# A change to a kernel

A Trainium2 kernel in raw Bass. Each change is traced through the code before it is run; then its result is given, and at the end why.

## The inputs

The reference program's inputs, by name, type and shape:

~~~text
x: float32 [8, 1024, 128]
adj: int32 [1024, 1024]
L0_gnn_Wq: float32 [128, 128]
L0_gnn_bq: float32 [128]
L0_gnn_Wk: float32 [128, 128]
L0_gnn_bk: float32 [128]
L0_gnn_Wv: float32 [128, 128]
L0_gnn_bv: float32 [128]
L0_gnn_Wo: float32 [128, 128]
L0_gnn_bo: float32 [128]
L0_gnn_gamma: float32 [128]
L0_gnn_beta: float32 [128]
L0_ffn_Wg: float32 [128, 8]
L0_ffn_bg: float32 [8]
L0_ffn_bias: float32 [8]
L0_ffn_W1: float32 [8, 128, 256]
L0_ffn_b1: float32 [8, 256]
L0_ffn_W2: float32 [8, 256, 128]
L0_ffn_b2: float32 [8, 128]
~~~

## The kernel

This version passes the check below. Parts that the changes do not touch are left out, as marked.

~~~python
from contextlib import ExitStack
import numpy as np
import concourse.bass as bass
from concourse import mybir
F32 = mybir.dt.float32
F32R = mybir.dt.float32r
BF16 = mybir.dt.bfloat16
I32 = mybir.dt.int32
ALU = mybir.AluOpType
ACT = mybir.ActivationFunctionType
AX = mybir.AxisListType
P = 128
B, N, D = 8, 1024, 128
H = 4
DH = D // H
TB = N // P
TILES = B * TB
QC = 512
NQ = N // QC
G = NQ * TB
E, HID = 8, 256
HC = HID // P
CH = B * N // QC
TC = QC // P
EPS = 1e-5
LOW = float(np.exp(np.float32(-10.0)))
HIGH = float(np.exp(np.float32(10.0)))
QK_PIECES = ((0, 0), (1, 0), (1, 1), (0, 1))
EXP_LN_SET = "natural_log_exp_and_others"
SCALE = float(DH) ** -0.5
STACK_DMAS = 2 * H * 4
STQ_DMAS = H * 4
ADDS = G - NQ
def adds_to(g):
    return g - g // TB
def build(nc, t):
    ctx = ExitStack()
    with ctx:
        def sb(name, shape, dt=F32, where=ctx):
            return where.enter_context(nc.sbuf_tensor(name, shape, dt))
        def sem(name):
            return ctx.enter_context(nc.semaphore(name))
        ident = sb("ident", [P, P])
        identb = sb("identb", [P, P], BF16)
        ones = sb("ones", [P, P])
        xall = sb("xall", [P, TILES, D])
        neghalf = sb("neghalf", [P, TILES])
# ... lines 48 to 50 left out
        wg = sb("wg", [P, E])
        gbias = sb("gbias", [P, E])
        gbias2 = sb("gbias2", [P, E])
        att = ExitStack()
        stack = [[sb(f"stack_{n}{i}", [P, H, N], F32R, att) for n in "qk"] for i in range(2)]
        bound = sb("bound", [P, TB, N], F32, att)
        probs = [sb(f"probs{i}", [P, H, QC], F32, att) for i in range(2)]
        xn = sb("xn", [P, TB, D], F32, att)
        xnb = [sb(f"xnb{i}", [P, TB, D], F32, att) for i in range(2)]
        xT = sb("xT", [P, N], F32, att)
        parts = [[sb(f"part_{n}{s}", [P, N], F32R, att) for s in ("hi", "lo")] for n in "qk"]
# ... lines 62 to 82 left out
        x2T = sb("x2T", [P, CH, QC])
        x2s = sb("x2s", [P, 2, QC])
        x2 = sb("x2", [P, 2, TC, D])
        w1 = sb("w1", [P, E, HID])
        w2 = sb("w2", [P, E, HC, D])
        b1 = sb("b1", [P, E, HC])
        b2 = sb("b2", [1, E, D])
        hid = [sb(f"hid{i}", [P, HC, QC]) for i in range(2)]
        st3 = sb("st3", [P, 2, TC, 6])
        mv3 = sb("mv3", [P, 2, TC, 2])
        rstd3 = sb("rstd3", [P, 2, TC])
        shift3 = sb("shift3", [P, 2, TC])
        logit = sb("logit", [P, TILES, E])
        rank8 = sb("rank8", [P, E])
        eq = sb("eq", [P, TILES, E])
        one1 = sb("one1", [P, TILES, E])
        one2 = sb("one2", [P, TILES, E])
        top = sb("top", [P, 7, TILES])
        comb = sb("comb", [P, TILES, E])
        sc = [ctx.enter_context(nc.psum_tensor(f"scores{i}", [P, 2, QC], F32)) for i in range(2)]
        pctx = [ctx.enter_context(nc.psum_tensor(f"pctx{i}", [P, QC], F32)) for i in range(2)]
        pden = ctx.enter_context(nc.psum_tensor("pden", [P, QC], F32))
        misc = ctx.enter_context(nc.psum_tensor("misc", [P, QC], F32))
        mask_banks = [sc[i][:, k, :].bitcast(BF16) for i in range(2) for k in range(2)]
        s_x0, s_x, s_adj, s_w, s_fw = (sem(f"s_{n}_loaded") for n in ("x0", "x", "adj", "w", "fw"))
        s_stk = [sem(f"s_stack{i}") for i in range(2)]
        s_stq = [sem(f"s_stack_q_end{i}") for i in range(2)]
# ... lines 110 to 113 left out
        s_st1, s_r1, s_xn, s_xb = sem("s_stats1"), sem("s_rstd1"), sem("s_xn"), sem("s_xn_bo")
# ... lines 115 to 117 left out
        s_V, s_Ve = sem("s_v"), sem("s_v_copied")
        s_S, s_e, s_p, s_U = sem("s_scores"), sem("s_exp"), sem("s_probs"), sem("s_pctx")
        s_den, s_ln, s_R, s_pc, s_add = (sem(f"s_{n}") for n in ("pden", "lnden", "rden", "part_ctx", "ctxs"))
        s_O, s_res = sem("s_oproj"), sem("s_res")
        s_st2, s_r2, s_ln2, s_x1 = sem("s_stats2"), sem("s_rstd2"), sem("s_ln2"), sem("s_x1")
        s_c1, s_c2 = sem("s_aggr1"), sem("s_aggr2")
        s_c3, s_st3, s_r3, s_x2 = sem("s_aggr3"), sem("s_stats3"), sem("s_rstd3"), sem("s_x2")
        s_lg, s_k, s_r8, s_dst = sem("s_logits"), sem("s_top2_steps"), sem("s_rank8"), sem("s_phase2")
        s_x2T, s_x2Te, s_g, s_gd = sem("s_x2T"), sem("s_x2T_copied"), sem("s_gates"), sem("s_comb")
        s_d, s_d2 = sem("s_dlogit"), sem("s_edlogit")
        s_up, s_h, s_y, s_acc, s_o = (sem(f"s_{n}") for n in ("up", "hidden", "y", "acc", "out"))
        block = ctx.enter_context(nc.Block())
        def batches(eng, batch):
            batch(0, 0, 0)
            with eng.Fori(0, (B - 2) // 2) as i:
                batch(i * 2 + 1, i, 1)
                batch(i * 2 + 2, i + 1, 0)
            batch(B - 1, (B - 1) // 2, 1)
        first = lambda b: isinstance(b, int) and b == 0
        last = lambda b: isinstance(b, int) and b == B - 1
        def wait_apart(eng, semaphore, count):
            eng.wait_ge(semaphore, count)
            if not isinstance(count, int):
                eng.nop(nofuse=True)
        def chunks(eng, chunk):
            chunk(0, 0)
            chunk(1, 1)
            with eng.Fori(1, CH // 2) as i:
                chunk(i * 2, 0)
                chunk(i * 2 + 1, 1)
        @block.sync
        def _(sp):
# ... lines 150 to 171 left out
            def batch(b, half, par):
                if not last(b):
                    stacks(b + 1, half + (1 if par else 0), 1 - par)
            stacks(0, 0, 0)
            batches(sp, batch)
            sp.wait_ge(s_U, B * G)
            sp.wait_ge(s_x1, B * NQ)
            sp.wait_ge(s_res, B * NQ)
            sp.dma_start(w1[:, :, :], t["L0_ffn_W1"].rearrange("e d f -> d e f")).then_inc(s_fw, 16)
            sp.dma_start(w2[:, :, :, :], t["L0_ffn_W2"].rearrange("e (c p) d -> p e c d", p=P)).then_inc(s_fw, 16)
            sp.dma_start(b1[:, :, :], t["L0_ffn_b1"].rearrange("e (c p) -> p e c", p=P),
                         allow_slow_non_contiguous=True).then_inc(s_fw, 16)
            sp.dma_start(b2[:, :, :], t["L0_ffn_b2"].rearrange("(a e) d -> a e d", a=1)).then_inc(s_fw, 16)
            sp.dma_start(wg[:, :], t["L0_ffn_Wg"]).then_inc(s_fw, 16)
            sp.dma_start(gbias[:, :], t["L0_ffn_bg"].partition_broadcast(P)).then_inc(s_fw, 16)
            sp.dma_start(gbias2[:, :], t["L0_ffn_bias"].partition_broadcast(P)).then_inc(s_fw, 16)
            ov = t["out"].rearrange("b (n p) d -> p (b n) d", p=P)
            with sp.Fori(0, CH) as c:
                sp.wait_ge(s_acc, (c + 1) * (E * TC))
# ... lines 191 to 193 left out
        def _(pool):
# ... lines 195 to 253 left out
            def batch(b, half, par):
# ... lines 255 to 272 left out
            pool.wait_ge(s_x0, 16)
# ... lines 274 to 286 left out
            def norm3(c, j):
                pool.wait_ge(s_st3, c + 1)
                pool.tensor_tensor(rstd3[:, j, :], mv3[:, j, :, 1], neghalf[:, 0:TC], ALU.pow).then_inc(s_r3, 1)
                pool.wait_ge(s_r3, c * 2 + 1)
                pool.tensor_tensor(shift3[:, j, :], mv3[:, j, :, 0], rstd3[:, j, :], ALU.mult).then_inc(s_r3, 1)
            chunks(pool, norm3)
        @block.tensor
        def _(pe):
# ... lines 295 to 422 left out
            pe.wait_ge(s_fw, 7 * 16)
            def gates(c, j):
                pe.wait_ge(s_x2, c + 1)
                if not (isinstance(c, int) and c < 2):
                    pe.wait_ge(s_x2Te, c * 2 - 2)
                for n in range(TC):
                    q = pe.transpose(sc[j][:, 0, P * n:P * (n + 1)], x2[:, j, n, :], ident[:, :])
                q.then_inc(s_x2T, 1)
                pe.wait_ge(s_x2Te, c * 2 + 2)
                if not (isinstance(c, int) and c < 2):
                    pe.wait_ge(s_lg, c - 1)
                for n in range(TC):
                    q = pe.matmul(pctx[j][:, E * n:E * (n + 1)], x2s[:, j, P * n:P * (n + 1)], wg[:, :],
                                  start=True, stop=True)
                q.then_inc(s_g, 1)
            chunks(pe, gates)
            pe.wait_ge(s_gd, 1)
            def experts(c):
                for e in range(E + 1):
                    if e < E:
                        if not (isinstance(c, int) and e < 2):
                            pe.wait_ge(s_h, c * (E * HC) + max(e - 1, 0) * HC)
                        for k in range(HC):
                            q = pe.matmul(sc[e % 2][:, k, :], w1[:, e, P * k:P * (k + 1)],
                                          x2T[:, bass.ds(c, 1), :], start=True, stop=True)
                        q.then_inc(s_up, 1)
                    if e > 0:
                        f = e - 1
                        y, hd = pctx[f % 2], hid[f % 2]
                        pe.wait_ge(s_h, c * (E * HC) + e * HC)
                        if not (isinstance(c, int) and f < 2):
                            pe.wait_ge(s_acc, c * (E * TC) + max(f - 1, 0) * TC)
                        for n in range(TC):
                            for k in range(HC):
                                pe.matmul(y[:, P * n:P * (n + 1)], hd[:, k, P * n:P * (n + 1)],
                                          w2[:, f, k, :], start=(k == 0), stop=False)
                            q = pe.matmul(y[:, P * n:P * (n + 1)], ones[0:1, 0:P], b2[0:1, f, :],
                                          start=False, stop=True)
                        q.then_inc(s_y, 1)
            experts(0)
            with pe.Fori(1, CH) as c:
                experts(c)
        @block.scalar
        def _(act):
# ... lines 467 to 534 left out
            act.wait_ge(s_fw, 7 * 16)
            def evacuate(c, j):
                act.wait_ge(s_x2T, c + 1)
                if not (isinstance(c, int) and c < 2):
                    act.wait_ge(s_g, c - 1)
                act.activation(x2s[:, j, :], sc[j][:, 0, :], ACT.Copy).then_inc(s_x2Te, 1)
                act.activation(x2T[:, bass.ds(c, 1), :], sc[j][:, 0, :], ACT.Copy).then_inc(s_x2Te, 1)
                act.wait_ge(s_g, c + 1)
                act.activation(logit[:, bass.ds(c * TC, TC), :],
                               pctx[j][:, 0:TC * E].rearrange("p (n e) -> p n e", n=TC), ACT.Copy).then_inc(s_lg, 1)
            chunks(act, evacuate)
            act.wait_ge(s_d, 1)
            act.activation(top[:, 5, :], top[:, 4, :], ACT.Exp).then_inc(s_d2, 1)
            def relu(c):
                for e in range(E):
                    act.wait_ge(s_up, c * E + e + 1)
                    if not (isinstance(c, int) and e < 2):
                        act.wait_ge(s_y, c * E + max(e - 1, 0))
                    for k in range(HC):
                        act.activation(hid[e % 2][:, k, :], sc[e % 2][:, k, :], ACT.Relu,
                                       bias=b1[:, e, k:k + 1]).then_inc(s_h, 1)
            relu(0)
            with act.Fori(1, CH) as c:
                relu(c)
        @block.vector
        def _(dve):
# ... lines 561 to 574 left out
            def fixup(mv, done):
                dve.tensor_scalar(mv[:, :, 0], mv[:, :, 0], -1.0, None, ALU.mult)
                dve.tensor_scalar(mv[:, :, 1], mv[:, :, 1], EPS, None, ALU.add).then_inc(done, 1)
# ... lines 578 to 670 left out
            dve.wait_ge(s_x1, B * NQ)
            dve.wait_ge(s_fw, 7 * 16)
            def norm3(c, j):
                dve.wait_ge(s_r3, c * 2 + 2)
                if not (isinstance(c, int) and c < 2):
                    dve.wait_ge(s_x2T, c - 1)
                for n in range(TC):
                    q = dve.tensor_scalar(x2[:, j, n, :], xall[:, bass.ds(c * TC + n, 1), :], rstd3[:, j, n:n + 1],
                                          shift3[:, j, n:n + 1], ALU.mult, ALU.add)
                q.then_inc(s_x2, 1)
            def stats3(c, j):
                for n in range(TC):
                    q = dve.bn_stats(st3[:, j, n, :], xall[:, bass.ds(c * TC + n, 1), :])
                q.then_inc(s_c3, 1)
                wait_apart(dve, s_c3, c * 2 + 1)
                for n in range(TC):
                    q = dve.bn_aggr(mv3[:, j, n, :], st3[:, j, n, :])
                q.then_inc(s_c3, 1)
                dve.wait_ge(s_c3, c * 2 + 2)
                fixup(mv3[:, j, :, :], s_st3)
            def chunk3(c, j):
                stats3(c, j)
                if not (isinstance(c, int) and c == 0):
                    norm3(c - 1, 1 - j)
            chunks(dve, chunk3)
            norm3(CH - 1, 1)
            steps = [0]
            def step(q):
                steps[0] += 1
                q.then_inc(s_k, 1)
                dve.wait_ge(s_k, steps[0])
            def per_expert(ap):
                return ap.unsqueeze(2).to_broadcast([P, TILES, E])
            def per_tile(ap):
                return ap.unsqueeze(1).to_broadcast([P, TILES, E])
            for e in range(E):
                q = dve.memset(rank8[:, e:e + 1], float(E - e))
            dve.wait_ge(s_lg, CH)
            step(dve.tensor_tensor(logit[:, :, :], logit[:, :, :], per_tile(gbias[:, :]), ALU.add))
            step(dve.tensor_tensor(logit[:, :, :], logit[:, :, :], per_tile(gbias2[:, :]), ALU.add))
            for best, (value, rank, one) in enumerate(((0, 2, one1), (1, 3, one2))):
                step(dve.tensor_reduce(top[:, value, :], logit[:, :, :], axis=AX.X, op=ALU.max))
                step(dve.tensor_tensor(eq[:, :, :], logit[:, :, :], per_expert(top[:, value, :]), ALU.is_equal))
                step(dve.tensor_tensor(eq[:, :, :], eq[:, :, :], per_tile(rank8[:, :]), ALU.mult))
                step(dve.tensor_reduce(top[:, rank, :], eq[:, :, :], axis=AX.X, op=ALU.max))
                step(dve.tensor_tensor(one[:, :, :], per_tile(rank8[:, :]), per_expert(top[:, rank, :]), ALU.is_equal))
                if best == 0:
                    step(dve.scalar_tensor_tensor(out=logit[:, :, :], in0=one1[:, :, :], scalar=-3e38,
                                                  in1=logit[:, :, :], op0=ALU.mult, op1=ALU.add))
            dve.tensor_tensor(top[:, 4, :], top[:, 1, :], top[:, 0, :], ALU.subtract).then_inc(s_d, 1)
            dve.wait_ge(s_d2, 1)
            step(dve.tensor_scalar(top[:, 6, :], top[:, 5, :], 1.0, None, ALU.add))
            step(dve.reciprocal(top[:, 6, :], top[:, 6, :]))
            step(dve.tensor_tensor(top[:, 5, :], top[:, 5, :], top[:, 6, :], ALU.mult))
            step(dve.tensor_tensor(one1[:, :, :], one1[:, :, :], per_expert(top[:, 6, :]), ALU.mult))
            step(dve.tensor_tensor(one2[:, :, :], one2[:, :, :], per_expert(top[:, 5, :]), ALU.mult))
            dve.tensor_tensor(comb[:, :, :], one1[:, :, :], one2[:, :, :], ALU.add).then_inc(s_gd, 1)
            dve.wait_ge(s_gd, 1)
            with dve.Fori(0, CH) as c:
                for e in range(E):
                    dve.wait_ge(s_y, c * E + e + 1)
                    for n in range(TC):
                        if e:
                            dve.wait_ge(s_acc, c * (E * TC) + (e - 1) * TC + n + 1)
                        tile = xall[:, bass.ds(c * TC + n, 1), :]
                        dve.scalar_tensor_tensor(out=tile, in0=pctx[e % 2][:, P * n:P * (n + 1)],
                                                 scalar=comb[:, bass.ds(c * TC + n, 1), e], in1=tile,
                                                 op0=ALU.mult, op1=ALU.add).then_inc(s_acc, 1)
INPUTS = ["x", "adj"] + [f"L0_gnn_{n}" for n in ("Wq", "bq", "Wk", "bk", "Wv", "bv", "Wo", "bo", "gamma", "beta")] \
    + [f"L0_ffn_{n}" for n in ("Wg", "bg", "bias", "W1", "b1", "W2", "b2")]
def kernel(**inputs):
# ... lines 742 to 745 left out
    for name in INPUTS:
        a = np.ascontiguousarray(inputs[name])
        arrays[f"in_{name}"] = a
        tensors[name] = nc.dram_tensor(f"in_{name}", a.shape, mybir.dt.from_np(a.dtype), kind="ExternalInput").ap()
    tensors["out"] = nc.dram_tensor("out_dram", (B, N, D), F32, kind="ExternalOutput").ap()
# ... lines 751 to 754 left out
~~~

## The check

Each version is built for the chip and then run in the instruction-level simulator with its race detector on. The run must end, and the outputs must be finite and agree with the reference within bounds. A version can fail by a data race, a semaphore race, a deadlock, NaN or inf, wrong values, a read of memory that it has not written, or a refusal by the build. The simulator fills memory that was never written with NaN and refuses most reads of bytes that still belong to an earlier tile.

## Change 1, to the kernel above

~~~diff
--- before.py
+++ after.py
@@ -29,7 +29,10 @@
 EXP_LN_SET = "natural_log_exp_and_others"
 SCALE = float(DH) ** -0.5
 STACK_DMAS = 2 * H * 4
+FW_DMAS = 8
 STQ_DMAS = H * 4
+BEFORE_EXP = 13
+TOP_STEPS = 20
 ADDS = G - NQ
 def adds_to(g):
     return g - g // TB
@@ -51,14 +54,16 @@
         wg = sb("wg", [P, E])
         gbias = sb("gbias", [P, E])
         gbias2 = sb("gbias2", [P, E])
+        b1 = sb("b1", [P, E, HC])
         att = ExitStack()
-        stack = [[sb(f"stack_{n}{i}", [P, H, N], F32R, att) for n in "qk"] for i in range(2)]
+        stack = [[sb(f"stack_{n}{i}", [P, H, N], F32R, att) for n in "qk"] for i in range(1)]
+        parts = [[sb(f"part_{n}{s}", [P, N], F32R, att) for s in ("hi", "lo")] for n in "qk"]
+        xn = sb("xn", [P, TB, D], F32, att)
+        xT = sb("xT", [P, N], F32, att)
+        stack += [[sb(f"stack_{n}1", [P, H, N], F32R, att) for n in "qk"]]
         bound = sb("bound", [P, TB, N], F32, att)
         probs = [sb(f"probs{i}", [P, H, QC], F32, att) for i in range(2)]
-        xn = sb("xn", [P, TB, D], F32, att)
         xnb = [sb(f"xnb{i}", [P, TB, D], F32, att) for i in range(2)]
-        xT = sb("xT", [P, N], F32, att)
-        parts = [[sb(f"part_{n}{s}", [P, N], F32R, att) for s in ("hi", "lo")] for n in "qk"]
         v = [sb(f"v{i}", [P, TB, D], F32, att) for i in range(2)]
         lnden = sb("lnden", [P, QC], F32, att)
         rden = [sb(f"rden{i}", [P, QC], F32, att) for i in range(2)]
@@ -80,25 +85,36 @@
         adj_in = bound[:, :, :].bitcast(I32)
         adj01 = [p[:, :, :].bitcast(BF16) for p in probs]
         att.close()
-        x2T = sb("x2T", [P, CH, QC])
-        x2s = sb("x2s", [P, 2, QC])
-        x2 = sb("x2", [P, 2, TC, D])
-        w1 = sb("w1", [P, E, HID])
-        w2 = sb("w2", [P, E, HC, D])
-        b1 = sb("b1", [P, E, HC])
-        b2 = sb("b2", [1, E, D])
-        hid = [sb(f"hid{i}", [P, HC, QC]) for i in range(2)]
-        st3 = sb("st3", [P, 2, TC, 6])
-        mv3 = sb("mv3", [P, 2, TC, 2])
-        rstd3 = sb("rstd3", [P, 2, TC])
-        shift3 = sb("shift3", [P, 2, TC])
-        logit = sb("logit", [P, TILES, E])
+        w1 = [sb(f"w1_{part}", [P, E, HC, P], F32R) for part in ("hi", "lo")]
+        w2 = [sb(f"w2_{part}", [P, E, HC, D], F32R) for part in ("hi", "lo")]
+        b2 = [sb(f"b2_{part}", [2 * E, D], F32R) for part in ("hi", "lo")]
+        pick = sb("pick", [2 * E, E, P], F32R)
+        raw = ExitStack()
+        w1_raw = sb("w1_raw", [P, E, HC, P], F32, raw)
+        w2_raw = sb("w2_raw", [P, E, HC, D], F32, raw)
+        b2_raw = sb("b2_raw", [2 * E, D], F32, raw)
+        raw.close()
+        x2 = sb("x2", [P, TC, D])
+        x2s = sb("x2s", [P, QC])
+        x2p = [[sb(f"x2_{part}{i}", [P, QC], F32R) for part in ("hi", "lo")] for i in range(2)]
+        st3 = sb("st3", [P, TC, 6])
+        mv3 = sb("mv3", [P, TC, 2])
+        rstd3 = sb("rstd3", [P, TC])
+        shift3 = sb("shift3", [P, TC])
+        logit = sb("logit", [P, TC, E])
         rank8 = sb("rank8", [P, E])
-        eq = sb("eq", [P, TILES, E])
-        one1 = sb("one1", [P, TILES, E])
-        one2 = sb("one2", [P, TILES, E])
-        top = sb("top", [P, 7, TILES])
-        comb = sb("comb", [P, TILES, E])
+        eq = sb("eq", [P, TC, E])
+        one1 = sb("one1", [P, TC, E])
+        one2 = sb("one2", [P, TC, E])
+        top = sb("top", [P, 7, TC])
+        comb = sb("comb", [P, TC, E])
+        comb2 = sb("comb2", [P, TC, 2 * E])
+        combT = [sb(f"combT{i}", [2 * E, QC], F32R) for i in range(2)]
+        ysb = sb("ysb", [P, QC])
+        pick_raw = sb("pick_raw", [2 * E, E, P])
+        act_r = [sb(f"relu{i}", [P, HC, QC]) for i in range(2)]
+        act_m = [sb(f"weighted{i}", [P, HC, QC]) for i in range(2)]
+        hid = [[sb(f"hid_{part}{i}", [P, HC, QC], F32R) for part in ("hi", "lo")] for i in range(2)]
         sc = [ctx.enter_context(nc.psum_tensor(f"scores{i}", [P, 2, QC], F32)) for i in range(2)]
         pctx = [ctx.enter_context(nc.psum_tensor(f"pctx{i}", [P, QC], F32)) for i in range(2)]
         pden = ctx.enter_context(nc.psum_tensor("pden", [P, QC], F32))
@@ -121,30 +137,33 @@
         s_O, s_res = sem("s_oproj"), sem("s_res")
         s_st2, s_r2, s_ln2, s_x1 = sem("s_stats2"), sem("s_rstd2"), sem("s_ln2"), sem("s_x1")
         s_c1, s_c2 = sem("s_aggr1"), sem("s_aggr2")
+        s_pick, s_r8 = sem("s_pick"), sem("s_rank8")
+        s_wp = sem("s_weight_parts")
         s_c3, s_st3, s_r3, s_x2 = sem("s_aggr3"), sem("s_stats3"), sem("s_rstd3"), sem("s_x2")
-        s_lg, s_k, s_r8, s_dst = sem("s_logits"), sem("s_top2_steps"), sem("s_rank8"), sem("s_phase2")
-        s_x2T, s_x2Te, s_g, s_gd = sem("s_x2T"), sem("s_x2T_copied"), sem("s_gates"), sem("s_comb")
-        s_d, s_d2 = sem("s_dlogit"), sem("s_edlogit")
-        s_up, s_h, s_y, s_acc, s_o = (sem(f"s_{n}") for n in ("up", "hidden", "y", "acc", "out"))
+        s_x2T, s_x2s, s_x2h, s_x2l = (sem(f"s_{n}") for n in ("x2T", "x2T_copied", "x2_upper", "x2_parts"))
+        s_g, s_lg, s_top, s_d2, s_gd = (sem(f"s_{n}") for n in ("gates", "logits", "top2", "edlogit", "comb"))
+        s_cTT, s_cT, s_cb = sem("s_combT"), sem("s_combT_copied"), sem("s_weight_spread")
+        s_up, s_relu, s_m, s_hh = (sem(f"s_{n}") for n in ("up", "relu", "weighted", "hidden_upper"))
+        s_hl = [sem(f"s_hidden_lower{k}") for k in range(HC)]
+        s_dn, s_ye, s_oT, s_oa, s_o = (sem(f"s_{n}") for n in ("down", "y_copied", "y_turned", "y_added", "out"))
         block = ctx.enter_context(nc.Block())
+        def in_pairs(eng, count, body):
+            body(0, 0, 0)
+            with eng.Fori(0, (count - 2) // 2) as i:
+                body(i * 2 + 1, i, 1)
+                body(i * 2 + 2, i + 1, 0)
+            body(count - 1, (count - 1) // 2, 1)
         def batches(eng, batch):
-            batch(0, 0, 0)
-            with eng.Fori(0, (B - 2) // 2) as i:
-                batch(i * 2 + 1, i, 1)
-                batch(i * 2 + 2, i + 1, 0)
-            batch(B - 1, (B - 1) // 2, 1)
+            in_pairs(eng, B, batch)
+        def chunks(eng, chunk):
+            in_pairs(eng, CH, chunk)
         first = lambda b: isinstance(b, int) and b == 0
         last = lambda b: isinstance(b, int) and b == B - 1
         def wait_apart(eng, semaphore, count):
             eng.wait_ge(semaphore, count)
             if not isinstance(count, int):
                 eng.nop(nofuse=True)
-        def chunks(eng, chunk):
-            chunk(0, 0)
-            chunk(1, 1)
-            with eng.Fori(1, CH // 2) as i:
-                chunk(i * 2, 0)
-                chunk(i * 2 + 1, 1)
+        at_end = lambda c: isinstance(c, int) and c == CH - 1
         @block.sync
         def _(sp):
             xv = t["x"].rearrange("b (n p) d -> p (b n) d", p=P)
@@ -172,22 +191,27 @@
             def batch(b, half, par):
                 if not last(b):
                     stacks(b + 1, half + (1 if par else 0), 1 - par)
+                    return
+                for done, dmas in ((s_stk, STACK_DMAS), (s_stq, STQ_DMAS)):
+                    sp.wait_ge(done[par], B // 2 * (16 * dmas))
+                sp.wait_ge(s_Ve, B * 2)
+                sp.wait_ge(s_xb, B * 2)
+                sp.dma_start(w1_raw[:, :, :, :].rearrange("p e c d -> p e (c d)"),
+                             t["L0_ffn_W1"].rearrange("e d f -> d e f")).then_inc(s_fw, 16)
+                sp.dma_start(w2_raw[:, :, :, :],
+                             t["L0_ffn_W2"].rearrange("e (c p) d -> p e c d", p=P)).then_inc(s_fw, 16)
+                for k in range(2):
+                    sp.dma_start(b2_raw[E * k:E * (k + 1), :], t["L0_ffn_b2"]).then_inc(s_fw, 16)
+                sp.dma_start(b1[:, :, :], t["L0_ffn_b1"].rearrange("e (c p) -> p e c", p=P),
+                             allow_slow_non_contiguous=True).then_inc(s_fw, 16)
+                sp.dma_start(wg[:, :], t["L0_ffn_Wg"]).then_inc(s_fw, 16)
+                sp.dma_start(gbias[:, :], t["L0_ffn_bg"].partition_broadcast(P)).then_inc(s_fw, 16)
+                sp.dma_start(gbias2[:, :], t["L0_ffn_bias"].partition_broadcast(P)).then_inc(s_fw, 16)
             stacks(0, 0, 0)
             batches(sp, batch)
-            sp.wait_ge(s_U, B * G)
-            sp.wait_ge(s_x1, B * NQ)
-            sp.wait_ge(s_res, B * NQ)
-            sp.dma_start(w1[:, :, :], t["L0_ffn_W1"].rearrange("e d f -> d e f")).then_inc(s_fw, 16)
-            sp.dma_start(w2[:, :, :, :], t["L0_ffn_W2"].rearrange("e (c p) d -> p e c d", p=P)).then_inc(s_fw, 16)
-            sp.dma_start(b1[:, :, :], t["L0_ffn_b1"].rearrange("e (c p) -> p e c", p=P),
-                         allow_slow_non_contiguous=True).then_inc(s_fw, 16)
-            sp.dma_start(b2[:, :, :], t["L0_ffn_b2"].rearrange("(a e) d -> a e d", a=1)).then_inc(s_fw, 16)
-            sp.dma_start(wg[:, :], t["L0_ffn_Wg"]).then_inc(s_fw, 16)
-            sp.dma_start(gbias[:, :], t["L0_ffn_bg"].partition_broadcast(P)).then_inc(s_fw, 16)
-            sp.dma_start(gbias2[:, :], t["L0_ffn_bias"].partition_broadcast(P)).then_inc(s_fw, 16)
             ov = t["out"].rearrange("b (n p) d -> p (b n) d", p=P)
             with sp.Fori(0, CH) as c:
-                sp.wait_ge(s_acc, (c + 1) * (E * TC))
+                sp.wait_ge(s_oa, c + 1)
                 sp.dma_start(ov[:, bass.ts(c, TC), :], xall[:, bass.ts(c, TC), :]).then_inc(s_o, 16)
             sp.wait_ge(s_o, CH * 16)
         @block.gpsimd
@@ -251,6 +275,17 @@
                     pool.wait_ge(s_add, b * ADDS + adds_to(g) - 1)
                 pool.tensor_tensor(ctxs[g // TB][:, :], ctxs[g // TB][:, :], part_ctx[(adds_to(g) - 1) % 2][:, :],
                                    ALU.add).then_inc(s_add, 1)
+            def into_parts(raw, parts, n):
+                upper, lower = parts
+                pool.tensor_scalar(upper, raw, 1.0, 0.0, ALU.mult, ALU.add).then_inc(s_wp, 1)
+                pool.wait_ge(s_wp, 2 * n + 1)
+                pool.tensor_tensor(lower, raw, upper.bitcast(F32), ALU.subtract).then_inc(s_wp, 1)
+            def weight_parts(n):
+                if n == 0:
+                    pool.wait_ge(s_fw, FW_DMAS * 16)
+                experts = slice(2 * (n % 4), 2 * (n % 4) + 2)
+                raw, w = ((w1_raw, w1), (w2_raw, w2))[n // 4]
+                into_parts(raw[:, experts, :, :], [part[:, experts, :, :] for part in w], n)
             def batch(b, half, par):
                 for g in range(G):
                     if g == 2 and not last(b):
@@ -270,6 +305,8 @@
                             xn_bias(b + 1, 1 - par)
                     if not first(b) and g in (10, 12, 13, 14):
                         norm2(b - 1, 1, (10, 12, 13, 14).index(g))
+                    if last(b) and g >= TB:
+                        weight_parts(g - TB)
             pool.wait_ge(s_x0, 16)
             pool.wait_ge(s_w, 160)
             rstd1_of(0)
@@ -284,12 +321,55 @@
             for qc in range(NQ):
                 for n in range(4):
                     norm2(B - 1, qc, n)
-            def norm3(c, j):
-                pool.wait_ge(s_st3, c + 1)
-                pool.tensor_tensor(rstd3[:, j, :], mv3[:, j, :, 1], neghalf[:, 0:TC], ALU.pow).then_inc(s_r3, 1)
-                pool.wait_ge(s_r3, c * 2 + 1)
-                pool.tensor_tensor(shift3[:, j, :], mv3[:, j, :, 0], rstd3[:, j, :], ALU.mult).then_inc(s_r3, 1)
-            chunks(pool, norm3)
+            into_parts(b2_raw[:, :], [part[:, :] for part in b2], TB)
+            pool.wait_ge(s_U, B * G)
+            pool.wait_ge(s_res, B * NQ)
+            pool.memset(pick_raw[:, :, :], 0.0).then_inc(s_pick, 1)
+            for k in range(2):
+                pool.wait_ge(s_pick, k + 1)
+                pool.affine_select(out=pick_raw[:, :, :], in_=pick_raw[:, :, :], compare_op=ALU.not_equal, fill=1.0,
+                                   base=-E * k, pattern=[[-1, E], [0, P]], channel_multiplier=1).then_inc(s_pick, 1)
+            pool.wait_ge(s_pick, 3)
+            pool.tensor_scalar(pick[:, :, :], pick_raw[:, :, :], 1.0, 0.0, ALU.mult, ALU.add).then_inc(s_pick, 1)
+            def norm3(p):
+                pool.wait_ge(s_st3, p + 1)
+                if not first(p):
+                    pool.wait_ge(s_x2, p)
+                pool.tensor_tensor(rstd3[:, :], mv3[:, :, 1], neghalf[:, 0:TC], ALU.pow).then_inc(s_r3, 1)
+                pool.wait_ge(s_r3, p * 2 + 1)
+                pool.tensor_tensor(shift3[:, :], mv3[:, :, 0], rstd3[:, :], ALU.mult).then_inc(s_r3, 1)
+            def x2_parts(p, j, lower):
+                if not lower:
+                    wait_apart(pool, s_x2s, p + 1)
+                    if not (isinstance(p, int) and p < 2):
+                        wait_apart(pool, s_up, p * E - E)
+                    pool.tensor_scalar(x2p[j][0][:, :], x2s[:, :], 1.0, 0.0, ALU.mult, ALU.add).then_inc(s_x2h, 1)
+                else:
+                    wait_apart(pool, s_x2h, p + 1)
+                    pool.tensor_tensor(x2p[j][1][:, :], x2s[:, :], x2p[j][0][:, :].bitcast(F32), ALU.subtract)\
+                        .then_inc(s_x2l, 1)
+            def lower_hidden(c, e):
+                pool.wait_ge(s_hh, c * (E * HC) + HC * e + 1)
+                if not (first(c) and e < 2):
+                    pool.wait_ge(s_dn, c * E + e - 1)
+                pool.tensor_tensor(hid[e % 2][1][:, 0, :], act_m[e % 2][:, 0, :], hid[e % 2][0][:, 0, :].bitcast(F32),
+                                   ALU.subtract).then_inc(s_hl[0], 1)
+            def chunk(c, half, par):
+                for e in range(E):
+                    if e >= 1:
+                        lower_hidden(c, e - 1)
+                    elif not first(c):
+                        lower_hidden(c - 1, E - 1)
+                    if not at_end(c):
+                        if e == 0:
+                            norm3(c + 1)
+                        if e in (3, 4):
+                            x2_parts(c + 1, 1 - par, e - 3)
+            norm3(0)
+            for k in range(2):
+                x2_parts(0, 0, k)
+            chunks(pool, chunk)
+            lower_hidden(CH - 1, E - 1)
         @block.tensor
         def _(pe):
             pe.wait_ge(s_w, 160)
@@ -420,48 +500,97 @@
             sums(B - 1, G - 1)
             context(B - 1, 1, G - 1)
             oproj(B - 1, 1, False)
-            pe.wait_ge(s_fw, 7 * 16)
-            def gates(c, j):
-                pe.wait_ge(s_x2, c + 1)
-                if not (isinstance(c, int) and c < 2):
-                    pe.wait_ge(s_x2Te, c * 2 - 2)
+            def turn_x2(p):
+                pe.wait_ge(s_x2, p + 1)
+                if first(p):
+                    pe.wait_ge(s_res, B * NQ)
+                else:
+                    pe.wait_ge(s_cT, p)
                 for n in range(TC):
-                    q = pe.transpose(sc[j][:, 0, P * n:P * (n + 1)], x2[:, j, n, :], ident[:, :])
+                    q = pe.transpose(misc[:, P * n:P * (n + 1)], x2[:, n, :], ident[:, :])
                 q.then_inc(s_x2T, 1)
-                pe.wait_ge(s_x2Te, c * 2 + 2)
-                if not (isinstance(c, int) and c < 2):
-                    pe.wait_ge(s_lg, c - 1)
+            def gates(p):
+                pe.wait_ge(s_x2s, p + 1)
                 for n in range(TC):
-                    q = pe.matmul(pctx[j][:, E * n:E * (n + 1)], x2s[:, j, P * n:P * (n + 1)], wg[:, :],
+                    q = pe.matmul(misc[:, E * n:E * (n + 1)], x2s[:, P * n:P * (n + 1)], wg[:, :],
                                   start=True, stop=True)
                 q.then_inc(s_g, 1)
-            chunks(pe, gates)
-            pe.wait_ge(s_gd, 1)
-            def experts(c):
-                for e in range(E + 1):
-                    if e < E:
-                        if not (isinstance(c, int) and e < 2):
-                            pe.wait_ge(s_h, c * (E * HC) + max(e - 1, 0) * HC)
-                        for k in range(HC):
-                            q = pe.matmul(sc[e % 2][:, k, :], w1[:, e, P * k:P * (k + 1)],
-                                          x2T[:, bass.ds(c, 1), :], start=True, stop=True)
-                        q.then_inc(s_up, 1)
-                    if e > 0:
-                        f = e - 1
-                        y, hd = pctx[f % 2], hid[f % 2]
-                        pe.wait_ge(s_h, c * (E * HC) + e * HC)
-                        if not (isinstance(c, int) and f < 2):
-                            pe.wait_ge(s_acc, c * (E * TC) + max(f - 1, 0) * TC)
-                        for n in range(TC):
-                            for k in range(HC):
-                                pe.matmul(y[:, P * n:P * (n + 1)], hd[:, k, P * n:P * (n + 1)],
-                                          w2[:, f, k, :], start=(k == 0), stop=False)
-                            q = pe.matmul(y[:, P * n:P * (n + 1)], ones[0:1, 0:P], b2[0:1, f, :],
-                                          start=False, stop=True)
-                        q.then_inc(s_y, 1)
-            experts(0)
-            with pe.Fori(1, CH) as c:
-                experts(c)
+            def turn_comb(p):
+                pe.wait_ge(s_gd, p + 1)
+                if not (isinstance(p, int) and p < 2):
+                    pe.wait_ge(s_oa, p - 1)
+                for n in range(TC):
+                    q = pe.transpose(misc[0:2 * E, P * n:P * (n + 1)], comb2[:, n, :], ident[:, :])
+                q.then_inc(s_cTT, 1)
+            def turn_y(c, p):
+                pe.wait_ge(s_ye, c + 1)
+                if p is not None:
+                    pe.wait_ge(s_lg, p + 1)
+                else:
+                    pe.wait_ge(s_cT, CH)
+                for n in range(TC):
+                    q = pe.transpose(misc[:, P * n:P * (n + 1)], ysb[:, P * n:P * (n + 1)], ident[:, :])
+                q.then_inc(s_oT, 1)
+            def up(c, par, e):
+                if e == 0:
+                    pe.wait_ge(s_x2l, c + 1)
+                if not (first(c) and e < 2):
+                    pe.wait_ge(s_relu, c * (E * HC) + HC * (e - 1))
+                hi, lo = x2p[par]
+                for k in range(HC):
+                    for n, (w, x) in enumerate(((0, hi), (0, lo), (1, hi))):
+                        q = pe.matmul(sc[e % 2][:, k, :], w1[w][:, e, k, :], x[:, :], start=(n == 0), stop=(n == 2))
+                q.then_inc(s_up, 1)
+            def spread_weight(c, par, e):
+                if e == 0:
+                    pe.wait_ge(s_cT, c + 1)
+                if not (first(c) and e < 2):
+                    pe.wait_ge(s_m, c * (E * HC) + HC * (e - 1))
+                pe.matmul(pctx[e % 2][:, :], pick[:, e, :], combT[par][:, :], start=True, stop=True).then_inc(s_cb, 1)
+            def down(c, par, e):
+                if e == 0:
+                    if not first(c):
+                        pe.wait_ge(s_ye, c)
+                    for part in b2:
+                        pe.matmul(pden[:, :], part[:, :], combT[par][:, :], start=(part is b2[0]), stop=False)
+                hi, lo = hid[e % 2]
+                pe.wait_ge(s_hh, c * (E * HC) + HC * (e + 1))
+                for w in range(2):
+                    for k in range(HC):
+                        pe.matmul(pden[:, :], w2[w][:, e, k, :], hi[:, k, :], start=False, stop=False)
+                for k in range(HC):
+                    pe.wait_ge(s_hl[k], c * E + e + 1)
+                    q = pe.matmul(pden[:, :], w2[0][:, e, k, :], lo[:, k, :], start=False,
+                                  stop=(e == E - 1 and k == HC - 1))
+                q.then_inc(s_dn, 1)
+            def chunk(c, half, par):
+                for e in range(E):
+                    up(c, par, e)
+                    spread_weight(c, par, e)
+                    if e >= 2:
+                        down(c, par, e - 2)
+                    elif not first(c):
+                        down(c - 1, 1 - par, E - 2 + e)
+                    if not at_end(c):
+                        if e == 2:
+                            turn_x2(c + 1)
+                        if e == 3:
+                            gates(c + 1)
+                    if e == 4 and not first(c):
+                        turn_y(c - 1, None if at_end(c) else c + 1)
+                    if e == 6 and not at_end(c):
+                        turn_comb(c + 1)
+            pe.wait_ge(s_fw, FW_DMAS * 16)
+            turn_x2(0)
+            gates(0)
+            turn_comb(0)
+            pe.wait_ge(s_wp, 18)
+            pe.wait_ge(s_pick, 4)
+            chunks(pe, chunk)
+            down(CH - 1, 1, E - 2)
+            down(CH - 1, 1, E - 1)
+            pe.wait_ge(s_oa, CH - 1)
+            turn_y(CH - 1, None)
         @block.scalar
         def _(act):
             def norm(p, k):
@@ -532,30 +661,60 @@
                 vcopy(0, 0, c)
             batches(act, batch)
             one_over_sums(B - 1, G - 1)
-            act.wait_ge(s_fw, 7 * 16)
-            def evacuate(c, j):
-                act.wait_ge(s_x2T, c + 1)
-                if not (isinstance(c, int) and c < 2):
-                    act.wait_ge(s_g, c - 1)
-                act.activation(x2s[:, j, :], sc[j][:, 0, :], ACT.Copy).then_inc(s_x2Te, 1)
-                act.activation(x2T[:, bass.ds(c, 1), :], sc[j][:, 0, :], ACT.Copy).then_inc(s_x2Te, 1)
-                act.wait_ge(s_g, c + 1)
-                act.activation(logit[:, bass.ds(c * TC, TC), :],
-                               pctx[j][:, 0:TC * E].rearrange("p (n e) -> p n e", n=TC), ACT.Copy).then_inc(s_lg, 1)
-            chunks(act, evacuate)
-            act.wait_ge(s_d, 1)
-            act.activation(top[:, 5, :], top[:, 4, :], ACT.Exp).then_inc(s_d2, 1)
-            def relu(c):
+            def copy_x2(p):
+                act.wait_ge(s_x2T, p + 1)
+                if not first(p):
+                    act.wait_ge(s_g, p)
+                    act.wait_ge(s_x2l, p)
+                act.activation(x2s[:, :], misc[:, :], ACT.Copy).then_inc(s_x2s, 1)
+            def exp_difference(p):
+                act.wait_ge(s_top, p * TOP_STEPS + BEFORE_EXP)
+                act.activation(top[:, 5, :], top[:, 4, :], ACT.Exp).then_inc(s_d2, 1)
+            def copy_comb(p, j):
+                act.wait_ge(s_cTT, p + 1)
+                if not (isinstance(p, int) and p < 2):
+                    act.wait_ge(s_cb, p * E - E)
+                act.activation(combT[j][:, :], misc[0:2 * E, :], ACT.Copy).then_inc(s_cT, 1)
+            def copy_y(c):
+                act.wait_ge(s_dn, c * E + E)
+                if not first(c):
+                    act.wait_ge(s_oT, c)
+                act.activation(ysb[:, :], pden[:, :], ACT.Copy).then_inc(s_ye, 1)
+            def relu(c, e):
+                act.wait_ge(s_up, c * E + e + 1)
+                if not (first(c) and e < 2):
+                    act.wait_ge(s_m, c * (E * HC) + HC * (e - 1))
+                for k in range(HC):
+                    act.activation(act_r[e % 2][:, k, :], sc[e % 2][:, k, :], ACT.Relu,
+                                   bias=b1[:, e, k:k + 1]).then_inc(s_relu, 1)
+            def upper_hidden(c, e):
+                if not (first(c) and e < 2):
+                    act.wait_ge(s_dn, c * E + e - 1)
+                for k in range(HC):
+                    act.wait_ge(s_m, c * (E * HC) + HC * e + k + 1)
+                    act.activation(hid[e % 2][0][:, k, :], act_m[e % 2][:, k, :], ACT.Copy).then_inc(s_hh, 1)
+            def chunk(c, half, par):
                 for e in range(E):
-                    act.wait_ge(s_up, c * E + e + 1)
-                    if not (isinstance(c, int) and e < 2):
-                        act.wait_ge(s_y, c * E + max(e - 1, 0))
-                    for k in range(HC):
-                        act.activation(hid[e % 2][:, k, :], sc[e % 2][:, k, :], ACT.Relu,
-                                       bias=b1[:, e, k:k + 1]).then_inc(s_h, 1)
-            relu(0)
-            with act.Fori(1, CH) as c:
-                relu(c)
+                    if e == 2 and not first(c):
+                        copy_y(c - 1)
+                    if not at_end(c):
+                        if e == 3:
+                            copy_x2(c + 1)
+                        if e == 5:
+                            exp_difference(c + 1)
+                        if e == 7:
+                            copy_comb(c + 1, 1 - par)
+                    relu(c, e)
+                    if e >= 1:
+                        upper_hidden(c, e - 1)
+                    elif not first(c):
+                        upper_hidden(c - 1, E - 1)
+            copy_x2(0)
+            exp_difference(0)
+            copy_comb(0, 0)
+            chunks(act, chunk)
+            upper_hidden(CH - 1, E - 1)
+            copy_y(CH - 1)
         @block.vector
         def _(dve):
             def stats1(p, half):
@@ -668,74 +827,120 @@
             residual(B - 1, 1, 1)
             stats2(B - 1, 1, 0)
             stats2(B - 1, 1, 1)
+            def stats3(p):
+                if not first(p):
+                    dve.wait_ge(s_r3, p * 2)
+                for n in range(TC):
+                    q = dve.bn_stats(st3[:, n, :], xall[:, bass.ds(p * TC + n, 1), :])
+                q.then_inc(s_c3, 1)
+                wait_apart(dve, s_c3, p * 2 + 1)
+                for n in range(TC):
+                    q = dve.bn_aggr(mv3[:, n, :], st3[:, n, :])
+                q.then_inc(s_c3, 1)
+                dve.wait_ge(s_c3, p * 2 + 2)
+                fixup(mv3[:, :, :], s_st3)
+            def norm3(p):
+                dve.wait_ge(s_r3, p * 2 + 2)
+                if not first(p):
+                    dve.wait_ge(s_x2T, p)
+                for n in range(TC):
+                    q = dve.tensor_scalar(x2[:, n, :], xall[:, bass.ds(p * TC + n, 1), :], rstd3[:, n:n + 1],
+                                          shift3[:, n:n + 1], ALU.mult, ALU.add)
+                q.then_inc(s_x2, 1)
+            def per_expert(ap):
+                return ap.unsqueeze(2).to_broadcast([P, TC, E])
+            def per_tile(ap):
+                return ap.unsqueeze(1).to_broadcast([P, TC, E])
+            def top2(p, part):
+                done = [0 if part == 0 else BEFORE_EXP]
+                def step(q):
+                    done[0] += 1
+                    q.then_inc(s_top, 1)
+                    dve.wait_ge(s_top, p * TOP_STEPS + done[0])
+                if part == 0:
+                    dve.wait_ge(s_g, p + 1)
+                    if not first(p):
+                        dve.wait_ge(s_top, p * TOP_STEPS)
+                    dve.tensor_tensor(logit[:, :, :], misc[:, 0:TC * E].rearrange("p (n e) -> p n e", n=TC),
+                                      per_tile(gbias[:, :]), ALU.add).then_inc(s_lg, 1)
+                    dve.wait_ge(s_lg, p + 1)
+                    step(dve.tensor_tensor(logit[:, :, :], logit[:, :, :], per_tile(gbias2[:, :]), ALU.add))
+                    for best, (value, rank, one) in enumerate(((0, 2, one1), (1, 3, one2))):
+                        step(dve.tensor_reduce(top[:, value, :], logit[:, :, :], axis=AX.X, op=ALU.max))
+                        step(dve.tensor_tensor(eq[:, :, :], logit[:, :, :], per_expert(top[:, value, :]), ALU.is_equal))
+                        step(dve.tensor_tensor(eq[:, :, :], eq[:, :, :], per_tile(rank8[:, :]), ALU.mult))
+                        step(dve.tensor_reduce(top[:, rank, :], eq[:, :, :], axis=AX.X, op=ALU.max))
+                        step(dve.tensor_tensor(one[:, :, :], per_tile(rank8[:, :]), per_expert(top[:, rank, :]),
+                                               ALU.is_equal))
+                        if best == 0:
+                            step(dve.scalar_tensor_tensor(out=logit[:, :, :], in0=one1[:, :, :], scalar=-3e38,
+                                                          in1=logit[:, :, :], op0=ALU.mult, op1=ALU.add))
+                    step(dve.tensor_tensor(top[:, 4, :], top[:, 1, :], top[:, 0, :], ALU.subtract))
+                    assert done[0] == BEFORE_EXP
+                    return
+                dve.wait_ge(s_d2, p + 1)
+                if not first(p):
+                    dve.wait_ge(s_cTT, p)
+                step(dve.tensor_scalar(top[:, 6, :], top[:, 5, :], 1.0, None, ALU.add))
+                step(dve.reciprocal(top[:, 6, :], top[:, 6, :]))
+                step(dve.tensor_tensor(top[:, 5, :], top[:, 5, :], top[:, 6, :], ALU.mult))
+                step(dve.tensor_tensor(one1[:, :, :], one1[:, :, :], per_expert(top[:, 6, :]), ALU.mult))
+                step(dve.tensor_tensor(one2[:, :, :], one2[:, :, :], per_expert(top[:, 5, :]), ALU.mult))
+                step(dve.tensor_tensor(comb[:, :, :], one1[:, :, :], one2[:, :, :], ALU.add))
+                step(dve.tensor_scalar(comb2[:, :, 0:E].bitcast(F32R), comb[:, :, :], 1.0, None, ALU.mult))
+                assert done[0] == TOP_STEPS
+                dve.tensor_tensor(comb2[:, :, E:], comb[:, :, :], comb2[:, :, 0:E], ALU.subtract).then_inc(s_gd, 1)
+            def weighted(c, e):
+                dve.wait_ge(s_cb, c * E + e + 1)
+                if not (first(c) and e < 2):
+                    dve.wait_ge(s_hh, c * (E * HC) + HC * (e - 1))
+                    for k in range(HC):
+                        dve.wait_ge(s_hl[k], c * E + e - 1)
+                for k in range(HC):
+                    dve.wait_ge(s_relu, c * (E * HC) + HC * e + k + 1)
+                    dve.tensor_tensor(act_m[e % 2][:, k, :], act_r[e % 2][:, k, :], pctx[e % 2][:, :], ALU.mult)\
+                        .then_inc(s_m, 1)
+            def lower_hidden(c, e):
+                dve.wait_ge(s_hh, c * (E * HC) + HC * (e + 1))
+                dve.wait_ge(s_m, c * (E * HC) + HC * (e + 1))
+                if not (first(c) and e < 2):
+                    dve.wait_ge(s_dn, c * E + e - 1)
+                dve.tensor_tensor(hid[e % 2][1][:, 1, :], act_m[e % 2][:, 1, :], hid[e % 2][0][:, 1, :].bitcast(F32),
+                                  ALU.subtract).then_inc(s_hl[1], 1)
+            def add_y(c):
+                dve.wait_ge(s_oT, c + 1)
+                tiles = xall[:, bass.ds(c * TC, TC), :]
+                dve.tensor_tensor(tiles, misc[:, :].rearrange("p (n d) -> p n d", n=TC), tiles, ALU.add)\
+                    .then_inc(s_oa, 1)
+            def chunk(c, half, par):
+                for e in range(E):
+                    weighted(c, e)
+                    if e >= 1:
+                        lower_hidden(c, e - 1)
+                    elif not first(c):
+                        lower_hidden(c - 1, E - 1)
+                    if not at_end(c):
+                        if e == 0:
+                            stats3(c + 1)
+                        if e == 1:
+                            norm3(c + 1)
+                        if e in (4, 5):
+                            top2(c + 1, e - 4)
+                    if e == 5 and not first(c):
+                        add_y(c - 1)
             dve.wait_ge(s_x1, B * NQ)
-            dve.wait_ge(s_fw, 7 * 16)
-            def norm3(c, j):
-                dve.wait_ge(s_r3, c * 2 + 2)
-                if not (isinstance(c, int) and c < 2):
-                    dve.wait_ge(s_x2T, c - 1)
-                for n in range(TC):
-                    q = dve.tensor_scalar(x2[:, j, n, :], xall[:, bass.ds(c * TC + n, 1), :], rstd3[:, j, n:n + 1],
-                                          shift3[:, j, n:n + 1], ALU.mult, ALU.add)
-                q.then_inc(s_x2, 1)
-            def stats3(c, j):
-                for n in range(TC):
-                    q = dve.bn_stats(st3[:, j, n, :], xall[:, bass.ds(c * TC + n, 1), :])
-                q.then_inc(s_c3, 1)
-                wait_apart(dve, s_c3, c * 2 + 1)
-                for n in range(TC):
-                    q = dve.bn_aggr(mv3[:, j, n, :], st3[:, j, n, :])
-                q.then_inc(s_c3, 1)
-                dve.wait_ge(s_c3, c * 2 + 2)
-                fixup(mv3[:, j, :, :], s_st3)
-            def chunk3(c, j):
-                stats3(c, j)
-                if not (isinstance(c, int) and c == 0):
-                    norm3(c - 1, 1 - j)
-            chunks(dve, chunk3)
-            norm3(CH - 1, 1)
-            steps = [0]
-            def step(q):
-                steps[0] += 1
-                q.then_inc(s_k, 1)
-                dve.wait_ge(s_k, steps[0])
-            def per_expert(ap):
-                return ap.unsqueeze(2).to_broadcast([P, TILES, E])
-            def per_tile(ap):
-                return ap.unsqueeze(1).to_broadcast([P, TILES, E])
+            dve.wait_ge(s_fw, FW_DMAS * 16)
             for e in range(E):
                 q = dve.memset(rank8[:, e:e + 1], float(E - e))
-            dve.wait_ge(s_lg, CH)
-            step(dve.tensor_tensor(logit[:, :, :], logit[:, :, :], per_tile(gbias[:, :]), ALU.add))
-            step(dve.tensor_tensor(logit[:, :, :], logit[:, :, :], per_tile(gbias2[:, :]), ALU.add))
-            for best, (value, rank, one) in enumerate(((0, 2, one1), (1, 3, one2))):
-                step(dve.tensor_reduce(top[:, value, :], logit[:, :, :], axis=AX.X, op=ALU.max))
-                step(dve.tensor_tensor(eq[:, :, :], logit[:, :, :], per_expert(top[:, value, :]), ALU.is_equal))
-                step(dve.tensor_tensor(eq[:, :, :], eq[:, :, :], per_tile(rank8[:, :]), ALU.mult))
-                step(dve.tensor_reduce(top[:, rank, :], eq[:, :, :], axis=AX.X, op=ALU.max))
-                step(dve.tensor_tensor(one[:, :, :], per_tile(rank8[:, :]), per_expert(top[:, rank, :]), ALU.is_equal))
-                if best == 0:
-                    step(dve.scalar_tensor_tensor(out=logit[:, :, :], in0=one1[:, :, :], scalar=-3e38,
-                                                  in1=logit[:, :, :], op0=ALU.mult, op1=ALU.add))
-            dve.tensor_tensor(top[:, 4, :], top[:, 1, :], top[:, 0, :], ALU.subtract).then_inc(s_d, 1)
-            dve.wait_ge(s_d2, 1)
-            step(dve.tensor_scalar(top[:, 6, :], top[:, 5, :], 1.0, None, ALU.add))
-            step(dve.reciprocal(top[:, 6, :], top[:, 6, :]))
-            step(dve.tensor_tensor(top[:, 5, :], top[:, 5, :], top[:, 6, :], ALU.mult))
-            step(dve.tensor_tensor(one1[:, :, :], one1[:, :, :], per_expert(top[:, 6, :]), ALU.mult))
-            step(dve.tensor_tensor(one2[:, :, :], one2[:, :, :], per_expert(top[:, 5, :]), ALU.mult))
-            dve.tensor_tensor(comb[:, :, :], one1[:, :, :], one2[:, :, :], ALU.add).then_inc(s_gd, 1)
-            dve.wait_ge(s_gd, 1)
-            with dve.Fori(0, CH) as c:
-                for e in range(E):
-                    dve.wait_ge(s_y, c * E + e + 1)
-                    for n in range(TC):
-                        if e:
-                            dve.wait_ge(s_acc, c * (E * TC) + (e - 1) * TC + n + 1)
-                        tile = xall[:, bass.ds(c * TC + n, 1), :]
-                        dve.scalar_tensor_tensor(out=tile, in0=pctx[e % 2][:, P * n:P * (n + 1)],
-                                                 scalar=comb[:, bass.ds(c * TC + n, 1), e], in1=tile,
-                                                 op0=ALU.mult, op1=ALU.add).then_inc(s_acc, 1)
+            q.then_inc(s_r8, 1)
+            dve.wait_ge(s_r8, 1)
+            stats3(0)
+            norm3(0)
+            top2(0, 0)
+            top2(0, 1)
+            chunks(dve, chunk)
+            lower_hidden(CH - 1, E - 1)
+            add_y(CH - 1)
 INPUTS = ["x", "adj"] + [f"L0_gnn_{n}" for n in ("Wq", "bq", "Wk", "bk", "Wv", "bv", "Wo", "bo", "gamma", "beta")] \
     + [f"L0_ffn_{n}" for n in ("Wg", "bg", "bias", "W1", "b1", "W2", "b2")]
 def kernel(**inputs):
~~~

### Trace

1. Diff hunks in order.
 - Constants `FW_DMAS`, `BEFORE_EXP`, `TOP_STEPS`.
 - SBUF: `b1` moves before `att`; `stack[0]`, `parts`, `xn`, `xT` become the front of `att`. After `att.close()` come `w1`, `w2`, `b2`, `pick`, then a `raw` scope that closes, then the working buffers.
 - Semaphores replaced; `in_pairs` now serves `batches` and `chunks`.
 - SP: eight weight loads move into the last batch; output waits on `s_oa`.
 - Pool: `weight_parts`, `pick`, `norm3`, `x2_parts`, half of `lower_hidden`.
 - PE: pipelined gates and experts; `misc` shared by four uses, `pden` accumulates y.
 - ACT: copies, relu, `upper_hidden`.
 - DVE: per-chunk `top2`, `weighted`, `lower_hidden`, `add_y`.

2. Layout, bytes per partition from the front of `att`. Old: `stack[0]` 0–32768, `parts` –49152, `xn` –53248, `xT` –57344, `stack[1]` –90112, `bound` –122880. New: `w1` –16384, `w2` –32768, `b2` –33792, `pick` –37888, `w1_raw` –46080, `w2_raw` –54272, `b2_raw` –54784. Everything used during batch 7 stays below 57344, so `stack[1]`, which batch 7 (par 1) reads, is untouched. The working set starts again at 37888: `x2` –39936, `x2s` –41984, `x2p` –50176, small buffers to about 51376, `combT` –53472 and –55520 roughly, then `ysb`, `pick_raw`, `act_r`, `act_m`, `hid`, ending near 94400. That is shorter than `att`, whose members did not grow; the persistent part grows by `b1`, 64 bytes.

3. Do the raw loads land on live bytes? SP waits `s_stk[1]` and `s_stq[1]` at four batches' totals (batches 1, 3, 5, 7), so the stack DMAs reading `parts` are complete; `s_Ve` and `s_xb` at `B * 2` cover `xT` and `xn`. `stacks`, `vcopy`, `xn_bias` and `split` are partly left out, so their counts per batch cannot be confirmed from printed lines. Loads: w1, w2, two b2, b1, wg, gbias, gbias2 make 8, which is `FW_DMAS`. The Trainium skill's DMA page says only the full count means data landed; every wait on `s_fw` uses 8*16.

4. Does pool overwrite `stack[0]` while PE still reads batch 6? `weight_parts(g - TB)` runs at g=8..15 of batch 7, n=0..7. By then pool has added partial contexts of batch 7, which follow batch 7's PE work, issued after batch 6's scores. `add_context` is partly left out, so that chain cannot be confirmed from printed lines. `s_wp`: 8 pairs plus the b2 pair (n=8, wait 17) give 18, and PE waits 18.

5. Do working buffers overwrite raw data too early? `st3` lies in `w2_raw`, expert 4, read by `weight_parts(6)`. DVE waits `s_x1, B * NQ` before `stats3(0)` and `rank8`. Pool issues the last `norm2` calls after all `weight_parts`; if `norm2` raises `s_x1` (its body is left out), those reads are finished. `combT[1]` overlaps `b2_raw`, but is written after `s_gd`, which descends from pool's `s_r3`, issued after the b2 split. `x2`, over `w1_raw`, waits `s_r3 >= 2`, also later on pool. `pick_raw`, in `stack[1]`, waits `s_U` and `s_res` at full count.

6. `pick`: memset 1, two selects to 3, copy 4; PE waits 4. Partition p is kept unless p - e - 8k = 0, so rows e and e+8 hold 1. With `combT` rows 0–7 upper and 8–15 lower, the matmul spreads the weight to 128 partitions. `b2_raw` repeats the eight rows, so the bias sum also uses both halves.

7. `misc` by turns for p. `turn_x2(p)` waits `s_cT >= p` (last copy of the previous comb). `gates(p)` waits `s_x2s >= p+1`. `turn_y(c-1, c+1)` waits `s_lg >= c+2`, so logits are read. `turn_comb(c+1)` waits `s_gd >= c+2` and `s_oa >= c`, so `add_y(c-1)` has read. For c=0 there is no `turn_y`, and p=1 rightly skips `s_oa`. At c=15 `turn_y(14, None)` waits `s_cT >= 16`; the final one waits `s_oa >= 15`. PE and the readers never share the bank.

8. `pden`: `down(c,0)` begins with the b2 matmul, start true only once, after `s_ye >= c`. For c=0 the bank's attention readers precede `s_res`, waited in `turn_x2(0)`. No other start flag strikes this bank while the group is open, which the Trainium skill's PSUM page requires. `sc`: `up(e)` waits `s_relu >= 16c+2(e-1)`, exactly relu e-2. `pctx`: the same number on `s_m`.

9. SBUF rings. `act_m` rewrite by `weighted(e)` waits `s_hh` 16c+2(e-1) and both `s_hl[k]` 8c+e-1: readers of e-2 done; e=0 gives 8c-1, previous expert 6. `hid` writes wait `s_dn >= 8c+e-1`, down(e-2). `x2p[j]` waits `s_up >= 8(p-1)`, all of chunk p-2. `combT[j]` waits `s_cb >= 8(p-1)`, and the b2 read came earlier on in-order PE. `x2s` waits `s_g` and `s_x2l >= p`.

10. Could ACT read `b1` unloaded, its `s_fw` wait having gone? `relu` waits `s_up`, from PE, which waited `s_fw` in full. Closed.

11. `top2` counts: 1 + 5 + 1 + 5 + 1 = 13 = `BEFORE_EXP`; part 1 adds 7, giving 20. Per chunk the base is 20p. `comb2` is rewritten after `s_cTT >= p`. `s_hl[0]` is raised only by pool and `s_hl[1]` only by DVE, so no count is met by a mixture.

12. Deadlock in middle chunk c? DVE e=0 stats3, pool e=0 norm3, DVE e=1 norm3, PE e=2 turn_x2 after down 0, ACT e=3 copy_x2, PE e=3 gates, DVE e=4 top2, PE e=4 turn_y, ACT e=5 exp, DVE e=5 part 1 and add_y, PE e=6 turn_comb, ACT e=7 copy_comb. Each consumer sits after its producer. The tight spot, PE e=4 waiting `s_lg`: DVE first needs `weighted(4)`, whose `up(4)` and `spread_weight(4)` precede that wait, and `lower_hidden(3)`, whose `s_dn` 8c+2 is down(1). No cycle. PE e=2 down 0 needs ACT `copy_y(c-1)`, which needs down(c-1,7) from PE e=1. Tail: lower 7, down 6 and 7, copy_y, turn_y, add_y all appear.

13. Legality: no GpSimd operand is PSUM; each DVE instruction has one PSUM input; every new F32R matmul operand is written as F32R. Accuracy: three products of upper and lower parts omit only lower times lower, and `pden` adds in FP32.

14. No printed line yields a fault. The riskiest new access is `st3` and `rank8` over `w2_raw`, closed by `dve.wait_ge(s_x1, B * NQ)` with pool's order; the early loads over `parts`, closed by the full `s_stk`/`s_stq` waits, come next. Some counts rest on omitted bodies. The forecast is a pass.

Verdict before the run: it passes the check (chance of passing: 77 in 100).

### Result

The version passed the check.

## Why change 1 passed

A near version failed with a data race:

~~~text
RaceCondition: Single-core race (core 0)
WRITE(w2_raw) without proper synchronization with prior op READ(xT) which is PE instruction #1554, but this WRITE is only synchronized with PE instructions through #1541. The current op is SDMA packets on HWDGE queue of SP (qSPDynamicHW) engines 0,1,2,3,4,5,6,7,8,9,10,11,12,13,14,15 (#397 on engine 0).
Prior Instruction I-2521 :  PE Matmult wait:S[s_qk_biased]>=R[PE_tmp_2376] out=[dt.float32@misc_set:[[512, 128], [1, 128]]] in=[dt.float32@wT_v_set:[[128, 128], [1, 128]], dt.float32@xT_set:[[1024, 128], [1, 128]]] start_tensor_calc=True stop_tensor_calc=True tile_size=(128, 128) tile_position=(0, 0) 
[cut]
~~~

From that version to this one:

~~~diff
--- before.py
+++ after.py
@@ -195,4 +195,6 @@
                 for done, dmas in ((s_stk, STACK_DMAS), (s_stq, STQ_DMAS)):
                     sp.wait_ge(done[par], B // 2 * (16 * dmas))
+                sp.wait_ge(s_Ve, B * 2)
+                sp.wait_ge(s_xb, B * 2)
                 sp.dma_start(w1_raw[:, :, :, :].rearrange("p e c d -> p e (c d)"),
                              t["L0_ffn_W1"].rearrange("e d f -> d e f")).then_inc(s_fw, 16)
~~~

The easiest place to break is the early load in SP's last `batch`. It starts while batch 7 still computes, and `w1_raw`, `w2_raw` and `b2_raw` reuse bytes of `parts`, `xn` and `xT`. Counted from the front of `att`, `w2_raw` covers 46080 to 54272 and `xT` covers 53248 to 57344, so they share 1024 bytes per partition.

The near version differs by two lines only, `sp.wait_ge(s_Ve, B * 2)` and `sp.wait_ge(s_xb, B * 2)`. Without them the message reports `WRITE(w2_raw)` unordered with `READ(xT)`, PE instruction #1554, while SP was synchronized with PE only through #1541. Its operands `wT_v` and `xT` show the V projection. The `s_stk` and `s_stq` waits cover the DMAs that read `parts`, and the run shows that they do not reach that matmul. `s_Ve` counts copies of V made after it, so that wait supplies the order; the body of `vcopy` is left out. `s_xb` likely guards `xn`, which the message does not name.

The deciding rule comes from the code's layout and the message: a DMA into reused bytes must be ordered after the last reader of those bytes in every buffer it covers. Later reuse of the raw bytes rests on `dve.wait_ge(s_x1, B * NQ)` and Pool's order; `pe.wait_ge(s_wp, 18)` keeps PE's expert matmuls from reading the weight parts before Pool has written them.

The trace in hindsight. The forecast was right. Step 3 decided it, naming `s_Ve` and `s_xb` as cover for `xT` and `xn`.

Step 2 is false where it says "Old: stack[0] 0–32768, parts –49152": those offsets belong to the changed version; before it, `stack[1]` held 32768 to 65536.

Step 13 is false in "each DVE instruction has one PSUM input": `norm3`'s `tensor_scalar` has none; the printed ones have at most one.

Step 14 is too narrow, though not false, in "the early loads over `parts`, closed by the full `s_stk`/`s_stq` waits": those loads also cover `xT` and `xn`, and the near run raced with those waits in place.

Steps 3, 4 and 5 rested on left-out bodies. The pass settles their order in the simulator; a chip was not run.

To carry over. When weights are prefetched into bytes of buffers still used by an earlier phase, add up the offsets and list every buffer covered. Then check that the DMA's issuing queue waits for the last reader of each one, the PE matmuls as well as the earlier DMAs.
